# A change to a kernel

A Trainium2 kernel in raw Bass. Each change is traced through the code before it is run; then its result is given, and at the end why.

## The inputs

From the reference program:

~~~python
kernel_name = 'mk_recurrent_d2_jaxref_r8_9d55b3'
~~~

The reference program's inputs, by name, type and shape:

~~~text
L0_attn_x: float32 [1, 2048, 128]
L0_attn_W: float32 [256, 128]
L0_ffn_conv_w: float32 [128, 128, 3]
L0_ffn_conv_b: float32 [128]
L0_ffn_wqkv: float32 [384, 128]
L0_ffn_bqkv: float32 [384]
L0_ffn_wo: float32 [128, 128]
L0_ffn_bo: float32 [128]
L0_ffn_ln1_g: float32 [128]
L0_ffn_ln1_b: float32 [128]
L0_ffn_gate_w: float32 [128, 8]
L0_ffn_gate_b: float32 [8]
L0_ffn_w1: float32 [8, 128, 512]
L0_ffn_b1: float32 [8, 512]
L0_ffn_w2: float32 [8, 512, 128]
L0_ffn_b2: float32 [8, 128]
L0_ffn_ln2_g: float32 [128]
L0_ffn_ln2_b: float32 [128]
L1_attn_w_norm: float32 [128]
L1_attn_W_in: float32 [512, 128]
L1_attn_W_dt: float32 [256, 256]
L1_attn_b_dt: float32 [256]
L1_attn_W_out: float32 [128, 256]
L1_ffn_Wr: float32 [128, 16]
L1_ffn_br: float32 [16]
L1_ffn_W1: float32 [16, 128, 512]
L1_ffn_W3: float32 [16, 128, 512]
L1_ffn_W2: float32 [16, 512, 128]
L1_ffn_gamma: float32 [16, 128]
L1_ffn_beta: float32 [16, 128]
~~~

## The kernel

This version passes the check below. Parts that the changes do not touch are left out, as marked.

~~~python
from contextlib import ExitStack
import concourse.bass as bass
from concourse import mybir
ALU = mybir.AluOpType
ACT = mybir.ActivationFunctionType
AX = mybir.AxisListType
F32 = mybir.dt.float32
BF16 = mybir.dt.bfloat16
U32 = mybir.dt.uint32
P = 128
N = 2048
T = N // P
CH = 512
C = N // CH
TC = CH // P
EPS = 1e-5
H = 16
DH = P // H
PARTS = 3
# ... lines 20 to 22 left out
RING = 4
VW = 32
E0, F0 = 8, 512
E1, F1 = 16, 512
# ... lines 27 to 32 stand in the diff
for _name, _w in (("ident", P), ("conv", 3 * P), ("qkv", 3 * P), ("gru", 2 * P),
                  ("wo", P), ("gate", E0), ("wr", E1), ("win", 2 * INNER), ("wdt", 2 * INNER),
                  ("wout", 2 * P)):
    MATS[_name] = (_at, _at + _w)
    _at += _w
MATS_W = _at
MATS_1 = MATS["gru"][1]
# ... lines 40 to 46 stand in the diff
ROWS = {}
_at = 0
for _name, _w in (("bv", P), ("bo", P), ("ln2_g", P), ("ln2_b", P),
                  ("gate_b", E0), ("br", E1), ("iota", NT)):
# ... lines 51 to 54 left out
PICK = 32
class Chain:
    def __init__(self, eng, sem):
        self.eng, self.sem, self.base, self.n = eng, sem, 0, 0
    def did(self, ins):
        ins.then_inc(self.sem, 1)
        self.n += 1
    def settle(self):
        self.eng.wait_ge(self.sem, self.base + self.n)
    def step(self, ins):
        self.did(ins)
        self.settle()
# ... lines 67 to 72 left out
        self.banks, self.before, at = steps, {}, 0
# ... lines 74 to 77 left out
    def n(self, step, c=None):
        return self.before[step] + (self.banks[step] if c is None else c + 1)
def bank_of(n):
    return (n - 1) % 8
def build(nc, x, mats, cols, rows, b2, gains, pick, tri, w1, w2, w_all, out):
    with ExitStack() as ctx:
        def sb(name, shape, dt=F32):
            return ctx.enter_context(nc.sbuf_tensor(name, shape, dt))
# ... lines 86 to 92 stand in the diff
        big = sb("big", [P, E1 * W_ALL])
        qf = big[:, 0:N]
        kf = big[:, N:2 * N]
        qparts = big[:, 2 * N:4 * N - N // 2].bitcast(BF16).rearrange("p (a n) -> p a n", a=PARTS)
        kparts = big[:, 4 * N - N // 2:5 * N].bitcast(BF16).rearrange("p (a n) -> p a n", a=PARTS)
        q_ring = big[:, 5 * N:7 * N].bitcast(BF16)
        k_ring = big[:, 7 * N:9 * N].bitcast(BF16)
        probs_f = big[:, 9 * N:11 * N]
# ... lines 101 to 106 left out
        ctx_sb = sb("ctx_sb", [P, T, P])
        mat_sb = sb("mat_sb", [P, MATS_W])
        col_sb = sb("col_sb", [P, COLS_W])
# ... lines 110 to 113 left out
        w1_buf = sb("w1_buf", [P, 2, F0])
# ... lines 115 to 128 left out
        x1 = xn
# ... lines 130 to 133 left out
        gate_parts = sb("gate_parts", [P, T, PARTS * PICK], BF16)
# ... lines 135 to 138 left out
        xn2 = xn
        xn2T = tmpT
        hN = ctx_sb
# ... lines 142 to 146 left out
        y1 = xcT[:, :].rearrange("p (t d) -> p t d", t=T)
        y2 = tmpT[:, :].rearrange("p (t d) -> p t d", t=T)
# ... lines 149 to 156 left out
        top_f = sb("top_f", [P, 2, T])
        wgt = sb("wgt", [P, 2, T])
        hot = w2_buf[:, 0, :].rearrange("p (k t e) -> p k t e", k=2, t=T)
        hot_w = sb("hot_w", [P, T, 2 * E1])
        hot_wT = ctx_sb[0:2 * E1, :, :].rearrange("p t d -> p (t d)")
        mask = sb("mask", [P, T, E1], BF16)
        reset = sb("reset", [P, E1, T])
        n_tiles = sb("n_tiles", [P, E1])
        end = sb("end", [P, E1])
# ... lines 166 to 175 stand in the diff
        y_ring = xnT[:, 0:LOOP * P].rearrange("p (s d) -> p s d", s=LOOP)
# ... lines 177 to 184 stand in the diff
            return mat_sb[:, MATS[name][0]:MATS[name][1]]
        def col(name, i=0):
            return col_sb[:, COLS[name][0] + i:COLS[name][0] + i + 1]
        def row(name):
            return row_sb[:, ROWS[name][0]:ROWS[name][1]]
        ident = mat("ident")
# ... lines 191 to 195 left out
        cols_in = sem("cols_in")
# ... lines 197 to 200 left out
        pool_chain = sem("pool_chain")
# ... lines 202 to 246 left out
        zero_out = sem("zero_out")
# ... lines 248 to 255 left out
        te_set = sem("te_set")
        scattered = sem("scattered")
# ... lines 258 to 262 left out
        s_gated = sem("s_gated")
        xt_in = [sem(f"xt_in{i}") for i in range(4)]
        xt_mm = sem("xt_mm")
# ... lines 266 to 269 left out
        gt_mm = sem("gt_mm")
        gt_act = sem("gt_act")
        yt_mm = sem("yt_mm")
        yt_dve = sem("yt_dve")
# ... lines 274 to 279 stand in the diff
        hot_act = sem("hot_act")
        gain_mm = sem("gain_mm")
        mixed = sem("mixed")
        silu1 = sem("silu1")
        done = sem("done")
        e_mm = sem("e_mm")
        e_act = sem("e_act")
# ... lines 287 to 296 left out
        C_MM = Steps(U=C, O=C, Y=C, G=1, p=C, s=2)
# ... lines 298 to 300 left out
        E_MM = Steps(R=C, S=C)
        D_MM = Steps(A=C, L=1, B=C, U=2 * C, K=1, M=2 * C, Z=2 * C, Y=C)
        D_ACT = Steps(A=C, B=C, U=2 * C, M=2 * C, Z=2 * C)
        D_DVE = Steps(L=1, K=1, Y=C)
        H1B, H3B, GB, XB, YB = 0, 2, 4, 5, 6
# ... lines 306 to 310 left out
        def d_free(eng):
            eng.wait_ge(z_used, 2 * C)
        @block.sync
        def _(sp):
# ... lines 315 to 323 left out
            for par in range(2):
                sp.dma_start(w1_buf[:, par, :], w1[par]).then_inc(w1_in[par], 16)
# ... lines 326 to 332 left out
            def load_head(h, landed):
                at = bass.ds((h % RING) * N, N)
                for a in range(PARTS):
# ... lines 336 to 339 left out
                    sp.dma_start(k_ring[rows_a, at],
                                 parts_dram[1, :, bass.ds(h * DH, DH), :]).then_inc(landed, 16)
            def place_maxima(m):
                sp.wait_ge(mt_copied, m + 1)
                at = (m // C % RING) * N + (m % C) * CH
                sp.dma_start(q_ring[MROW:KS, bass.ds(at, CH)], mT[:, :]).then_inc(m_rows, 16)
# ... lines 346 to 364 left out
            sp.wait_ge(o_used, H)
            sp.wait_ge(c_mm, 1)
            for k in range(4):
                w = E1 * W_ALL // 4
                sp.dma_start(big[:, k * w:(k + 1) * w], w_all[:, k * w:(k + 1) * w]).then_inc(wall_in, 16)
            for e in range(2, E0, 2):
                for par in range(2):
                    sp.wait_ge(h_mm, C * FT * (e + par - 1))
                    sp.dma_start(w1_buf[:, par, :], w1[e + par]).then_inc(w1_in[par], 16)
                    sp.wait_ge(y_mm, C * FT * (e + par - 1))
                    sp.dma_start(w2_buf[:, par, :], w2[e + par]).then_inc(w2_in[par], 16)
# ... lines 376 to 400 stand in the diff
                sp.dma_start(xo[:, c * TC:(c + 1) * TC, :], x_sb[:, c * TC:(c + 1) * TC, :]).then_inc(out_done, 16)
            sp.wait_ge(out_done, 16 * C)
        @block.gpsimd
        def _(pool):
            ch = Chain(pool, pool_chain)
            nc.gpsimd.memset(xnT[:, 0:1], 0.0).then_inc(edges_set, 1)
            pool.wait_ge(edges_set, 1)
            nc.gpsimd.memset(xnT[:, N + 1:N + 2], 0.0).then_inc(edges_set, 1)
# ... lines 409 to 413 left out
            pool.wait_ge(consts_set, 1)
            ch.step(nc.gpsimd.memset(Vh[:, :, :], 0.0))
            ch.step(nc.gpsimd.memset(Vh[:, :, DH:DH + 1], 1.0))
            nc.gpsimd.memset(gate_parts[:, :, :], 0.0).then_inc(consts_set, 1)
# ... lines 418 to 427 stand in the diff
            def split_maxima(m):
                pool.wait_ge(mx_chunk, m + 1)
                ch.step(nc.gpsimd.tensor_tensor(m_parts[:, 0, :], neg_m[:, :], zeros[:, :], ALU.add))
                ch.step(nc.gpsimd.tensor_tensor(m_rest[:, :], neg_m[:, :], m_parts[:, 0, :], ALU.subtract))
                ch.step(nc.gpsimd.tensor_tensor(m_parts[:, 1, :], m_rest[:, :], zeros[:, :], ALU.add))
                ch.step(nc.gpsimd.tensor_tensor(m_rest[:, :], m_rest[:, :], m_parts[:, 1, :], ALU.subtract))
                nc.gpsimd.tensor_tensor(m_parts[:, 2, :], m_rest[:, :], zeros[:, :], ALU.add).then_inc(mp_ready, 1)
# ... lines 435 to 438 left out
            with pool.Fori(1, C) as m:
# ... lines 440 to 442 left out
            with pool.Fori(0, H - 1) as h:
                with pool.Fori(0, C) as c:
                    m = C * (h + 1) + c
                    ch.at(start + 4 * m)
                    pool.wait_ge(mt_ready, m)
# ... lines 448 to 467 stand in the diff
            act.dma_start(mat_sb[:, P:MATS_1], mats[:, P:MATS_1]).then_inc(mats_in, 16)
            act.dma_start(col_sb[:, :], cols[:, :]).then_inc(cols_in, 16)
            act.dma_start(row_sb[:, :], rows.partition_broadcast(P)).then_inc(rows_in, 16)
# ... lines 471 to 475 left out
            nc.scalar.copy(ident_bf[:, :], ident).then_inc(identb_set, 1)
            for c in range(C):
                n = PA_MM.n("T", c)
                act.wait_ge(pa_mm, n)
                nc.scalar.copy(xnT[:, 1 + c * CH:1 + (c + 1) * CH], PS[:, bank_of(n), :]).then_inc(pa_act, 1)
            act.wait_ge(cols_in, 16)
            for c in range(C):
                n = PA_MM.n("X", c)
                act.wait_ge(pa_mm, n)
                nc.scalar.activation(xcT[:, c * CH:(c + 1) * CH], PS[:, bank_of(n), :], ACT.Identity,
                                     bias=col("conv_b")).then_inc(pa_act, 1)
# ... lines 487 to 495 left out
            for c in range(C):
# ... lines 497 to 499 left out
                nc.scalar.activation(sT[:, at], PS[:, bank_of(n), :], ACT.Relu).then_inc(gru_sig, 1)
                nc.scalar.activation(sig_h[:, at], PS[:, bank_of(n), :], ACT.Sigmoid).then_inc(pa_act, 1)
                n = PA_MM.n("GD", 2 * c + 1)
                act.wait_ge(pa_mm, n)
                nc.scalar.activation(gate_z[:, at], PS[:, bank_of(n), :], ACT.Sigmoid).then_inc(gru_sig, 1)
                nc.scalar.activation(gate_c[:, at], PS[:, bank_of(n), :], ACT.Sigmoid, scale=-1.0).then_inc(pa_act, 1)
            def copy_maxima(m):
# ... lines 507 to 509 left out
                nc.scalar.copy(mT[:, :], PS[0:PARTS * TC, MISC, 0:P // 2].bitcast(BF16)).then_inc(mt_copied, 1)
# ... lines 511 to 517 left out
            def copy_output(h):
# ... lines 519 to 521 left out
                nc.scalar.copy(o_sum[:, :], PS[:, PVB, :]).then_inc(o_copied, 1)
# ... lines 523 to 536 left out
            for c in range(C):
                act.wait_ge(c_mm, C_MM.n("U", c))
                nc.scalar.copy(ctxT[:, c * CH:(c + 1) * CH], PS[:, bank_of(C_MM.n("U", c)), :]).then_inc(c_act, 1)
# ... lines 540 to 543 left out
            for c in range(C):
                act.wait_ge(c_mm, C_MM.n("Y", c))
                nc.scalar.activation(x1T[:, c * CH:(c + 1) * CH], PS[:, bank_of(C_MM.n("Y", c)), :], ACT.Identity,
                                     bias=col("ln1_b"), scale=col("ln1_g")).then_inc(c_act, 1)
            act.wait_ge(probs_exp, 1)
            nc.scalar.activation(gate_p[:, :, :], gate_p[:, :, :], ACT.Exp).then_inc(probs_exp, 1)
            for c in range(C):
                act.wait_ge(c_mm, C_MM.n("p", c))
                nc.scalar.copy(pT[:, c * CH:(c + 1) * CH], PS[0:E0, bank_of(C_MM.n("p", c)), :]).then_inc(c_act, 1)
            for c in range(2):
                act.wait_ge(c_mm, C_MM.n("s", c))
                nc.scalar.copy(p_stack[:, c * 2 * CH:(c + 1) * 2 * CH],
                               PS[0:PARTS * PICK, bank_of(C_MM.n("s", c)), :].bitcast(BF16)).then_inc(c_act, 1)
            def rectify(e, c, f):
# ... lines 558 to 561 left out
                act.nop().then_inc(bias_seen, 1)
                nc.scalar.activation(h_relu[:, f % 2, :], PS[:, HB + f % 2, :], ACT.Relu,
                                     bias=col_sb[:, bass.ds(COLS["b1"][0] + e * FT + f, 1)]).then_inc(h_act, 1)
# ... lines 565 to 567 left out
            with act.Fori(1, E0) as e:
                for c in range(C):
                    for f in range(FT):
                        rectify(e, c, f)
# ... lines 572 to 579 stand in the diff
                    .then_inc(ln_std, 1)
            for c in range(C):
                act.wait_ge(norm2, c + 1)
                nc.scalar.activation(x1[:, c * TC:(c + 1) * TC, :], x1[:, c * TC:(c + 1) * TC, :], ACT.Silu)\
# ... lines 584 to 590 left out
            for c in range(C):
                act.wait_ge(d_mm, D_MM.n("A", c))
                nc.scalar.copy(xn2T[:, c * CH:(c + 1) * CH], PS[:, bank_of(D_MM.n("A", c)), :]).then_inc(d_act, 1)
            act.wait_ge(rms_inv, 1)
            act.wait_ge(norm3, T)
            for t in range(T):
                nc.scalar.activation(hN[:, t, :], xn2[:, t, :], ACT.Copy, scale=rms[:, t:t + 1]).then_inc(h_norm, 1)
            act.wait_ge(route_exp, 1)
            nc.scalar.activation(rp[:, :, :], rp[:, :, :], ACT.Exp).then_inc(route_exp, 1)
            for c in range(C):
                act.wait_ge(d_mm, D_MM.n("B", c))
                nc.scalar.activation(hT[:, c * CH:(c + 1) * CH], PS[:, bank_of(D_MM.n("B", c)), :], ACT.Copy,
                                     scale=col("w_norm")).then_inc(d_act, 1)
# ... lines 604 to 609 left out
            for j in range(2):
                for c in range(C):
                    n = D_MM.n("M", j * C + c)
                    act.wait_ge(d_mm, n)
                    if j:
                        act.wait_ge(te_set, 1)
                    nc.scalar.activation(lam[j][:, c * CH:(c + 1) * CH], PS[:, bank_of(n), :], ACT.Sigmoid,
                                         bias=col("b_dt", j)).then_inc(d_act, 1)
            act.wait_ge(pos_set, 1)
            for j in range(2):
                for c in range(C):
# ... lines 621 to 624 left out
                    nc.scalar.activation(z_tmp[c], PS[:, bank_of(n), :], ACT.Silu).then_inc(d_act, 1)
            def copy_slots(n, k):
                act.wait_ge(xt_mm, n + 1)
                if not (isinstance(n, int) and n < 4):
                    act.wait_ge(g_mm, n - 3)
                nc.scalar.copy(xtT[:, k % 4, :], PS[:, XB, 0:P]).then_inc(xt_act, 1)
# ... lines 631 to 635 left out
            def copy_hidden(n, k):
# ... lines 637 to 639 left out
                nc.scalar.copy(hidT[:, k % 2, :], PS[:, GB, :]).then_inc(gt_act, 1)
            def roots(b, half):
                act.wait_ge(y_var, b + 1)
                at = slice(4 * half, 4 * half + 4)
                nc.scalar.activation(y_rstd[:, at], y_rstd[:, at], ACT.Sqrt).then_inc(y_std, 1)
# ... lines 645 to 666 left out
            for c in range(C):
                act.wait_ge(hot_mm, c + 1)
                nc.scalar.copy(hot_wT[:, c * CH:(c + 1) * CH], PS[0:2 * E1, c, :]).then_inc(hot_act, 1)
# ... lines 670 to 674 left out
        def _(dve):
            ch = Chain(dve, dve_chain)
            v = nc.vector
            def norm_stats(buf, c):
# ... lines 679 to 684 left out
                v.tensor_scalar(rstd[:, c * TC:(c + 1) * TC], moments[:, c * TC:(c + 1) * TC, 1], EPS, None,
                                ALU.add).then_inc(ln_var, 1)
            def norm_apply(out_buf, buf, c, calls, tile_done):
                dve.wait_ge(ln_std, C * calls + c + 1)
                ch.step(v.reciprocal(rstd[:, c * TC:(c + 1) * TC], rstd[:, c * TC:(c + 1) * TC]))
                for t in range(c * TC, (c + 1) * TC):
                    v.tensor_scalar(out_buf[:, t, :], buf[:, t, :], moments[:, t, 0:1], rstd[:, t:t + 1],
                                    ALU.subtract, ALU.mult).then_inc(tile_done, 1)
# ... lines 693 to 709 left out
            for c in range(C):
                n = PA_MM.n("V", c)
                dve.wait_ge(pa_mm, n)
                v.tensor_tensor(V[:, c * TC:(c + 1) * TC, :],
                                PS[:, bank_of(n), :].rearrange("p (t d) -> p t d", t=TC),
                                row("bv").unsqueeze(1).broadcast_to([P, TC, P]), ALU.add).then_inc(pa_dve, 1)
# ... lines 716 to 723 left out
            def maxima(m, c, upto=TC, since=0):
                for j in range(since, upto):
                    if j == 0 and not (isinstance(m, int) and m < 2):
                        dve.wait_ge(mx_chunk, m - 1)
                    for half in range(2):
                        dve.wait_ge(mx_ready, 8 * m + 2 * j + half + 1)
# ... lines 730 to 738 left out
            def normalise(h):
                dve.wait_ge(ot_ready, h + 1)
                o = PS[:, MISC, :].rearrange("p (i c w) -> p i c w", i=TC, c=C)
                inv = o_inv[:, :].rearrange("p (i c) -> p i c", i=TC)
                ch.step(v.reciprocal(inv, o[:, :, :, DH]))
                v.tensor_tensor(ctx_sb[:, :, bass.ds(h * DH, DH)].rearrange("p (c i) d -> p i c d", c=C),
                                o[:, :, :, 0:DH], inv.unsqueeze(3).broadcast_to([P, TC, C, DH]),
# ... lines 746 to 752 stand in the diff
            with dve.Fori(1, H - 2) as h:
                ch.at(start + h)
                m = C * h + C + 1
                maxima(m, 1)
# ... lines 757 to 774 left out
            for c in range(C + 1):
                if c < C:
                    n = C_MM.n("O", c)
                    dve.wait_ge(c_mm, n)
                    v.tensor_tensor(chunk(x1, c), PS[:, bank_of(n), :].rearrange("p (t d) -> p t d", t=TC),
                                    bc("bo"), ALU.add).then_inc(c_dve, 1)
# ... lines 781 to 785 left out
            v.tensor_tensor(gate_p[:, :, :], PS[:, bank_of(C_MM.n("G")), 0:T * E0].rearrange("p (t e) -> p t e", e=E0),
                            row("gate_b").unsqueeze(1).broadcast_to([P, T, E0]), ALU.add).then_inc(c_dve, 1)
# ... lines 788 to 794 left out
            v.tensor_tensor(gate_p[:, :, :], gate_p[:, :, :], gate_s[:, :].unsqueeze(2).broadcast_to([P, T, E0]),
                            ALU.mult).then_inc(pp_ready, 1)
# ... lines 797 to 804 left out
            dve.nop().then_inc(pp_ready, 1)
# ... lines 806 to 825 left out
            for c in range(C + 1):
                if c < C:
                    dve.wait_ge(e_act, c + 1)
                    norm_stats(x1, c)
                if c > 0:
# ... lines 831 to 833 left out
                    v.tensor_tensor(chunk(x1, c - 1), chunk(x1, c - 1), bc("ln2_b"), ALU.add).then_inc(norm2, 1)
            for c in range(C):
# ... lines 836 to 838 left out
                v.tensor_tensor(chunk(x1, c), chunk(x1, c),
                                PS[:, bank_of(n + C), :].rearrange("p (t d) -> p t d", t=TC),
                                ALU.mult).then_inc(e_dve, 1)
                dve.wait_ge(e_dve, c + 1)
                v.tensor_tensor(chunk(x_sb, c), chunk(x_sb, c), chunk(x1, c), ALU.add).then_inc(x_ready, 1)
# ... lines 844 to 850 left out
            v.tensor_scalar(rms[:, :], rms[:, :], EPS, None, ALU.add).then_inc(rms_sum, 1)
            dve.wait_ge(rms_root, 1)
            v.reciprocal(rms[:, :], rms[:, :]).then_inc(rms_inv, 1)
# ... lines 854 to 856 left out
            v.tensor_tensor(rp[:, :, :], PS[:, bank_of(D_MM.n("L")), 0:T * E1].rearrange("p (t e) -> p t e", e=E1),
                            row("br").unsqueeze(1).broadcast_to([P, T, E1]), ALU.add).then_inc(d_dve, 1)
# ... lines 859 to 877 left out
                ch.did(v.tensor_tensor(hot[:, k, :, :], row("iota")[:, 0:E1].unsqueeze(1).broadcast_to([P, T, E1]),
                                       over_e(top_f[:, k, :]), ALU.is_equal))
            ch.settle()
            v.tensor_tensor(mask[:, :, :], hot[:, 0, :, :], hot[:, 1, :, :], ALU.add).then_inc(mask_set, 1)
# ... lines 882 to 888 left out
            ch.step(v.tensor_scalar(te_thr[:, :], row("iota")[:, 0:T], float(P), None, ALU.mult))
# ... lines 890 to 896 left out
            ch.step(v.tensor_tensor(n_tiles[:, :], end[:, :], n_tiles[:, :], ALU.subtract))
            ch.step(v.scalar_tensor_tensor(upto[:, :, :], n_tiles[:, :].unsqueeze(2).broadcast_to([P, E1, T]), float(P),
                                           upto[:, :, :], ALU.mult, ALU.add))
            v.tensor_tensor(place[:, :, :], upto[:, :, :].rearrange("p e t -> p t e"), kb[:, 0, :, :],
                            ALU.add).then_inc(d_dve, 1)
            dve.wait_ge(d_dve, D_DVE.n("K"))
            for k in range(2):
                ch.did(v.tensor_tensor(hot_w[:, :, k * E1:(k + 1) * E1], hot[:, k, :, :], over_e(wgt[:, k, :]), ALU.mult))
            ch.settle()
# ... lines 906 to 918 stand in the diff
                ch.step(v.tensor_tensor_scan(lam[j][:, :], lam[j][:, :], u[j][:, :], 0.0, ALU.mult, ALU.subtract))
            for j in range(2):
                for c in range(C):
                    dve.wait_ge(d_act, D_ACT.n("Z", j * C + c))
                    v.tensor_tensor(lam[j][:, c * CH:(c + 1) * CH], lam[j][:, c * CH:(c + 1) * CH], z_tmp[c],
                                    ALU.mult).then_inc(z_used, 1)
            for c in range(C):
                n = D_MM.n("Y", c)
                dve.wait_ge(d_mm, n)
                v.tensor_tensor(chunk(s1, c), PS[:, bank_of(n), :].rearrange("p (t d) -> p t d", t=TC),
                                chunk(xn2, c), ALU.add).then_inc(d_dve, 1)
            dve.wait_ge(d_dve, D_DVE.n("Y"))
            dve.nop().then_inc(s_gated, C)
# ... lines 932 to 941 stand in the diff
                ch.did(dve.nop())
                ch.step(v.bn_aggr(y_mom[:, k, :], y_st[:, k, :]))
                if k % 4 == 3:
                    v.tensor_scalar(y_rstd[:, k - 3:k + 1], y_mom[:, k - 3:k + 1, 1], EPS, None, ALU.add)                        .then_inc(y_var, 1)
            def finish_outputs(b, half):
                dve.wait_ge(y_std, b + 1)
                at = slice(4 * half, 4 * half + 4)
                ch.step(v.reciprocal(y_rstd[:, at], y_rstd[:, at]))
                for k in range(4 * half, 4 * half + 4):
                    ch.did(v.tensor_scalar(y_ring[:, k, :], y_ring[:, k, :], y_mom[:, k, 0:1], y_rstd[:, k:k + 1],
                                           ALU.subtract, ALU.mult))
                ch.settle()
                dve.nop().then_inc(y_norm, 1)
            def experts_dve(b, first, last):
                for k in range(LOOP):
                    n = LOOP * b + k
                    if not (last and k == LOOP - 1):
# ... lines 959 to 969 stand in the diff
            start = ch.total()
            with dve.Fori(1, NT // LOOP - 1) as b:
                ch.at(start + (b - 1) * per)
                experts_dve(b, False, False)
                assert ch.n == per, ch.n
            ch.at(start + (NT // LOOP - 2) * per)
            experts_dve(NT // LOOP - 1, False, True)
# ... lines 977 to 983 stand in the diff
                ch.did(v.tensor_tensor(chunk(y2, c), chunk(y2, c), g2, ALU.mult))
                ch.settle()
                ch.step(v.tensor_tensor(chunk(y1, c), chunk(y1, c), chunk(y2, c), ALU.add))
                v.tensor_tensor(chunk(y1, c), chunk(y1, c), shift, ALU.add).then_inc(mixed, 1)
            for c in range(C):
                dve.wait_ge(silu1, c + 1)
                ch.step(v.tensor_tensor(chunk(y1, c), chunk(y1, c), chunk(s1, c), ALU.mult))
                v.tensor_tensor(chunk(x_sb, c), chunk(x_sb, c), chunk(y1, c), ALU.add).then_inc(done, 1)
        @block.tensor
        def _(pe):
            pe.wait_ge(ident_in, 16)
            def transposes(c):
                def mms(bank):
                    for i in range(TC):
                        pe.wait_ge(xn_ready, c * TC + i + 1)
                        last = pe.transpose(bank[:, i * P:(i + 1) * P], xn[:, c * TC + i, :], ident)
                    return last
                return mms
            def conv(c):
                def mms(bank):
                    pe.wait_ge(pa_act, min(c + 2, C))
                    for k in range(3):
                        last = pe.matmul(bank, mat("conv")[:, k * P:(k + 1) * P], xnT[:, c * CH + k:c * CH + k + CH],
# ... lines 1007 to 1012 left out
            def values(c):
                def mms(bank):
                    for i in range(TC):
                        t = c * TC + i
                        last = pe.matmul(bank[:, i * P:(i + 1) * P], xcT[:, t * P:(t + 1) * P],
# ... lines 1018 to 1020 left out
            def first(step, c, mms):
                mms(PS[:, bank_of(PA_MM.n(step, c)), :]).then_inc(pa_mm, 1)
# ... lines 1023 to 1053 left out
            def scores_tile(h, k, i):
                if isinstance(h, int) and h == H - 1 and k > 0:
                    pe.wait_ge(exp_done, (h * T + k - 1) * C + i + 1)
                elif isinstance(h, int) and h == H - 1 and i >= 2:
                    pe.wait_ge(mx_used, 2 * T * H)
                elif not (isinstance(h, int) and h == 0 and k == 0 and i < 2):
                    pe.wait_ge(exp_done, (h * T + k) * C + i - 1)
                pe.matmul(PS[:, scores_bank(h, i), :], k_ring[0:KS, bass.ds(slot(h) + k * P, P)],
                          q_ring[0:KS, bass.ds(slot(h) + i * CH, CH)], start=True, stop=True).then_inc(s_ready, 1)
# ... lines 1063 to 1126 left out
            pe.wait_ge(o_used, H - 1)
            turn_output(H - 1, None)
            pe.wait_ge(o_used, H)
            pe.wait_ge(mx_used, 8 * H * C)
            pe.wait_ge(mats2_in, 16)
            pe.wait_ge(small_in, 64)
            def fill(step, c, mms):
                mms(PS[:, bank_of(C_MM.n(step, c)), :]).then_inc(c_mm, 1)
            def turn_tiles(src, ready=None):
                def mms(bank):
                    for i in range(TC):
                        last = pe.transpose(bank[:, i * P:(i + 1) * P], src(i), ident)
# ... lines 1139 to 1142 left out
            for c in range(C):
                def mms(bank):
                    for i in range(TC):
                        at = slice((c * TC + i) * P, (c * TC + i + 1) * P)
                        pe.matmul(bank[:, i * P:(i + 1) * P], ctxT[:, at], mat("wo"), start=True, stop=False)
                        last = pe.matmul(bank[:, i * P:(i + 1) * P], xcT[:, at], ident, start=False, stop=True)
# ... lines 1149 to 1151 left out
            def gate(c):
                pe.wait_ge(c_act, C_ACT.n("Y", c))
                for t in range(c * TC, (c + 1) * TC):
                    last = pe.matmul(PS[:, bank_of(C_MM.n("G")), t * E0:(t + 1) * E0], x1T[:, t * P:(t + 1) * P],
# ... lines 1156 to 1166 left out
            for c in range(C):
                def mms(bank):
                    for i in range(TC):
                        last = pe.transpose(bank[0:E0, i * P:(i + 1) * P], gate_p[:, c * TC + i, :], ident)
# ... lines 1171 to 1174 left out
            for c in range(2):
                def mms(bank):
                    for i in range(2 * TC):
                        last = pe.transpose(bank[0:PARTS * PICK, i * P // 2:(i + 1) * P // 2].bitcast(BF16),
# ... lines 1179 to 1190 left out
            def hidden(e, par, c, f, loads):
                unit = (e * C + c) * FT + f
                if c == 0 and f == 0:
                    pe.wait_ge(w1_in[par], 16 * loads)
# ... lines 1195 to 1200 left out
            def add_up(e, par, c, f, loads, last):
                unit = (e * C + c) * FT + f
                if c == 0 and f == 0:
                    pe.wait_ge(w2_in[par], 16 * loads)
                pe.wait_ge(h_dve, unit + 1)
                pe.matmul(PS[:, c, :], w2_buf[:, par, f * P:(f + 1) * P], h_wt[:, f, :],
                          start=False, stop=last and f == FT - 1).then_inc(y_mm, 1)
            def experts(pair, final):
                per = C * FT
# ... lines 1210 to 1223 left out
            def fill(step, c, mms):
                mms(PS[:, bank_of(E_MM.n(step, c) + C), :]).then_inc(e_mm, 1)
# ... lines 1226 to 1228 left out
                fill("R", c, turn_tiles(lambda i: ctxT[:, (c * TC + i) * P:(c * TC + i + 1) * P]))
            for c in range(C):
                fill("S", c, turn_tiles(lambda i: sT[:, (c * TC + i) * P:(c * TC + i + 1) * P]))
            def fill(step, c, mms):
                mms(PS[:, bank_of(D_MM.n(step, c)), :]).then_inc(d_mm, 1)
            pe.wait_ge(e_act, C)
            pe.wait_ge(e_dve, C)
            def logits(c):
                pe.wait_ge(d_act, D_ACT.n("A", c))
                for t in range(c * TC, (c + 1) * TC):
                    last = pe.matmul(PS[:, bank_of(D_MM.n("L")), t * E1:(t + 1) * E1], xn2T[:, t * P:(t + 1) * P],
# ... lines 1240 to 1267 left out
            for j in range(2):
                for c in range(C):
                    def mms(bank):
                        for i in range(2):
                            at = (i * 2 + j) * P
                            last = pe.matmul(bank, mat("wdt")[:, at:at + P], u[i][:, c * CH:(c + 1) * CH],
# ... lines 1274 to 1285 left out
            for c in range(C):
                def mms(bank):
                    for i in range(TC):
                        at = slice((c * TC + i) * P, (c * TC + i + 1) * P)
                        for j in range(2):
                            last = pe.matmul(bank[:, i * P:(i + 1) * P], lam[j][:, at],
                                             mat("wout")[:, j * P:(j + 1) * P], start=(j == 0), stop=(j == 1))
                    return last
                pe.wait_ge(z_used, C + c + 1)
                pe.wait_ge(d_act, D_ACT.n("Z", c))
                fill("Y", c, mms)
            def expert(n):
                return pe.value_load(te_i[0:1, bass.ds(n, 1)], min_val=0, max_val=E1 - 1)
            def turn_slots(n, k, loads):
# ... lines 1300 to 1306 stand in the diff
                if not (isinstance(n, int) and n < 2):
                    pe.wait_ge(g_dve, n - 1)
                for b, w in ((H1B, 0), (H3B, F1)):
                    mm = pe.matmul(PS[:, b + k % 2, :], xtT[:, k % 4, :], big[:, bass.ds(e * W_ALL + w, F1)],
                                   start=True, stop=True)
                mm.then_inc(g_mm, 1)
            def turn_hidden(n, k):
                pe.wait_ge(g_dve, n + 1)
                if not (isinstance(n, int) and n == 0):
# ... lines 1316 to 1341 left out
            pe.wait_ge(te_set, 1)
# ... lines 1343 to 1352 left out
            pe.wait_ge(gt_act, NT)
            pe.wait_ge(g_act, NT)
            pe.wait_ge(g_dve, NT)
# ... lines 1356 to 1359 left out
            pe.wait_ge(yt_dve, NT)
            pe.wait_ge(xt_act, NT)
# ... lines 1362 to 1370 left out
def kernel(**inputs):
# ... lines 1372 to 1376 left out
    def tiles(w):
        *lead, k, n = w.shape
        w = w.reshape(*lead, k // P, P, n)
        return np.ascontiguousarray(np.swapaxes(w, -3, -2)).reshape(*lead, P, k // P * n)
    mats = {"gru": g["L0_attn_W"].T, "conv": g["L0_ffn_conv_w"].transpose(1, 2, 0).reshape(P, 3 * P),
            "qkv": g["L0_ffn_wqkv"].T, "ident": np.eye(P, dtype=np.float32), "wo": g["L0_ffn_wo"].T,
            "gate": g["L0_ffn_gate_w"], "wr": g["L1_ffn_Wr"], "win": g["L1_attn_W_in"].T,
            "wdt": tiles(g["L1_attn_W_dt"].T), "wout": tiles(g["L1_attn_W_out"].T)}
    bqkv = g["L0_ffn_bqkv"].reshape(3, P)
# ... lines 1386 to 1392 stand in the diff
    gamma, beta = g["L1_ffn_gamma"], g["L1_ffn_beta"]
    gains = np.zeros((2, E1, 3, P), np.float32)
    gains[0, :, 0], gains[1, :, 1], gains[0, :, 2], gains[1, :, 2] = gamma, gamma, beta, beta
    w_all = np.concatenate([g["L1_ffn_W1"], g["L1_ffn_W3"], tiles(g["L1_ffn_W2"])], axis=2)
    pick = np.zeros((PARTS, PICK, E0, P), np.uint16)
    for e in range(E0):
        pick[:, e, e] = 0x3F80
    arrays = {
        "x": g["L0_attn_x"].reshape(N, P),
# ... lines 1402 to 1420 left out
~~~

## The check

Each version is built for the chip and then run in the instruction-level simulator with its race detector on. The run must end, and the outputs must be finite and agree with the reference within bounds. A version can fail by a data race, a semaphore race, a deadlock, NaN or inf, wrong values, a read of memory that it has not written, or a refusal by the build. The simulator fills memory that was never written with NaN and refuses most reads of bytes that still belong to an earlier tile.

## Change 1, to the kernel above

~~~diff
--- before.py
+++ after.py
@@ -27,6 +27,7 @@
 FT = F0 // P
 LOOP = 8
 NT = LOOP * -(-((2 * N + (P - 1) * E1) // P) // LOOP)
+ROW_W = P + 2
 INNER = 2 * P
 MATS = {}
 _at = 0
@@ -40,7 +41,7 @@
 COLS = {}
 _at = 0
 for _name, _w in (("conv_b", 1), ("bq", 1), ("bk", 1), ("b1", E0 * FT), ("b_dt", 2), ("w_norm", 1),
-                  ("ln1_g", 1), ("ln1_b", 1)):
+                  ("ln1_g", 1), ("ln1_b", 1), ("token", T), ("spare", 1)):
     COLS[_name] = (_at, _at + _w)
     _at += _w
 COLS_W = _at
@@ -86,7 +87,8 @@
         def sem(name):
             return ctx.enter_context(nc.semaphore(name))
         x_sb = sb("x_sb", [P, T, P])
-        xn = sb("xn", [P, T, P])
+        xn_rows = sb("xn_rows", [P, T, ROW_W])
+        xn = xn_rows[:, :, 0:P]
         xnT = sb("xnT", [P, N + 2])
         sT = sb("sT", [P, N])
         xcT = sb("xcT", [P, N])
@@ -166,10 +168,13 @@
         pos = sb("pos", [P, 2, T])
         pos_i = sb("pos_i", [P, 2, T], U32)
         te_thr = sb("te_thr", [P, T])
-        te = sb("te", [1, NT])
+        te = sb("te", [P, NT])
+        other = sb("other", [P, 4])
+        dest = sb("dest", [P, LOOP], U32)
         te_i = sb("te_i", [1, NT], U32)
-        te_cmp = hN[0:1, 0:NT * E1 // P, :].rearrange("p a b -> p (a b)").rearrange("p (t e) -> p t e", e=E1)
-        xt = w1_buf[:, 0, :].rearrange("p (s d) -> p s d", s=4)
+        te_cmp = hN[:, 0:NT * E1 // P, :].rearrange("p a b -> p (a b)").rearrange("p (t e) -> p t e", e=E1)
+        xt = gate_parts[:, :, :].rearrange("p t w -> p (t w)").bitcast(F32)[:, 0:4 * ROW_W]\
+            .rearrange("p (s w) -> p s w", s=4)
         xtT = w1_buf[:, 1, :].rearrange("p (s d) -> p s d", s=4)
         hid = Vo[:, 0:2 * CH].rearrange("p (s f) -> p s f", s=2)
         hidT = w2_buf
@@ -177,8 +182,10 @@
         y_mom = sb("y_mom", [P, LOOP, 2])
         y_st = sb("y_st", [P, LOOP, 6])
         y_rstd = sb("y_rstd", [P, LOOP])
-        xg_dram = nc.dram_tensor("xg_dram", [NT * P, P], F32, kind="Internal").ap()
-        yg_dram = nc.dram_tensor("yg_dram", [NT * P, P], F32, kind="Internal").ap()
+        FILL = NT // 4
+        empty = ctx_sb[:, :, :].rearrange("p t d -> p (t d)")[:, 0:FILL * ROW_W].rearrange("p (n w) -> p n w", w=ROW_W)
+        xg_dram = nc.dram_tensor("xg_dram", [NT * P, ROW_W], F32, kind="Internal").ap()
+        yt_dram = nc.dram_tensor("yt_dram", [3 * N + P, P], F32, kind="Internal").ap()
         PS = ctx.enter_context(nc.psum_tensor("PS", [P, 8, CH], F32))
         parts_dram = nc.dram_tensor("parts_dram", [2, PARTS, P, N], BF16, kind="Internal").ap()
         def mat(name):
@@ -274,6 +281,8 @@
         y_var = sem("y_var")
         y_std = sem("y_std")
         y_norm = sem("y_norm")
+        other_set = sem("other_set")
+        dest_set = sem("dest_set")
         y_out = sem("y_out")
         rows_back = [sem(f"rows_back{c}") for c in range(C)]
         hot_mm = sem("hot_mm")
@@ -376,25 +385,27 @@
             sp.wait_ge(scattered, 16 * 2 * T)
             def load_tile(n, k):
                 sp.dma_start(xt[:, k, :], xg_dram[bass.ds(n * P, P), :]).then_inc(xt_in[k], 16)
-            def store_tiles(b, half):
-                sp.wait_ge(y_norm, b + 1)
-                sp.dma_start(yg_dram[bass.ds(b * 4 * P, 4 * P), :].rearrange("(t p) d -> p t d", p=P),
-                             y_ring[:, 4 * half:4 * half + 4, :]).then_inc(y_out, 16)
-            d_free(sp)
             for k in range(4):
                 load_tile(k, k)
             for k in range(4):
                 sp.wait_ge(xt_mm, k + 1)
+                sp.wait_ge(dest_set, k + 1)
                 load_tile(4 + k, k)
             with sp.Fori(1, NT // LOOP) as b:
                 for half in range(2):
                     for k in range(4):
                         n = LOOP * b + 4 * half + k
                         sp.wait_ge(xt_mm, n - 3)
+                        sp.wait_ge(dest_set, n - 3)
                         load_tile(n, k)
-                    store_tiles(2 * b - 2 + half, half)
-            for half in range(2):
-                store_tiles(NT // 4 - 2 + half, half)
+            d_free(sp)
+            sp.wait_ge(s_gated, C)
+            sp.wait_ge(y_out, 16 * NT)
+            for c in range(C):
+                for k, y in enumerate((y1, y2)):
+                    at = k * N + c * CH
+                    sp.dma_start(y[:, c * TC:(c + 1) * TC, :],
+                                 yt_dram[at:at + CH, :].rearrange("(t p) d -> p t d", p=P)).then_inc(rows_back[c], 16)
             xo = out.rearrange("(t p) d -> p t d", p=P)
             for c in range(C):
                 sp.wait_ge(done, c + 1)
@@ -418,10 +429,12 @@
             pool.wait_ge(consts_set, 2)
             ch.step(nc.gpsimd.memset(reset[:, :, :], 1.0))
             ch.step(nc.gpsimd.memset(reset[:, :, 0:1], 0.0))
-            ch.step(nc.gpsimd.memset(ctx_sb[:, :, :], 0.0))
-            for k in range(NT // T):
-                pool.dma_start(xg_dram.rearrange("(p n) d -> p (n d)", p=P)[:, k * N:(k + 1) * N],
-                               ctx_sb[:, :, :].rearrange("p t d -> p (t d)")).then_inc(zero_out, 16)
+            ch.step(nc.gpsimd.memset(empty[:, :, :], 0.0))
+            pool.wait_ge(cols_in, 16)
+            ch.step(nc.gpsimd.tensor_copy(empty[:, :, P:P + 1], col("spare").unsqueeze(1).broadcast_to([P, FILL, 1])))
+            for k in range(NT // FILL):
+                pool.dma_start(xg_dram.rearrange("(n p) d -> p n d", p=P)[:, k * FILL:(k + 1) * FILL, :],
+                               empty[:, :, :]).then_inc(zero_out, 16)
             def copy_values(h):
                 pool.wait_ge(consts_set, 1)
                 nc.gpsimd.tensor_copy(Vh[:, :, 0:DH], V[:, :, bass.ds(h * DH, DH)]).then_inc(v_ready, 1)
@@ -448,20 +461,25 @@
                     split_maxima(m)
                 pool.wait_ge(pv_done, (h + 1) * T)
                 copy_values(h + 1)
-            pool.wait_ge(zero_out, 16 * (NT // T))
+            pool_total = start + 4 * C * H
+            pool.wait_ge(zero_out, 16 * (NT // FILL))
             pool.wait_ge(pos_set, 1)
             for t in range(T):
                 for k in range(2):
                     pool.indirect_dma_start(xg_dram[:, :], bass.IndirectOffsetOnAxis(ap=pos_i[:, k, t:t + 1], axis=0),
-                                            xn2[:, t, :], None).then_inc(scattered, 16)
-            d_free(pool)
-            pool.wait_ge(s_gated, C)
-            pool.wait_ge(y_out, 16 * (NT // 4))
-            for t in range(T):
-                for k, y in enumerate((y1, y2)):
-                    pool.indirect_dma_start(y[:, t, :], None, yg_dram[:, :],
-                                            bass.IndirectOffsetOnAxis(ap=pos_i[:, k, t:t + 1], axis=0))\
-                        .then_inc(rows_back[t // TC], 16)
+                                            xn_rows[:, t, :], None).then_inc(scattered, 16)
+            def scatter_outputs(b, half):
+                pool.wait_ge(y_norm, b + 1)
+                ch.did(pool.nop())
+                for k in range(4 * half, 4 * half + 4):
+                    pool.indirect_dma_start(yt_dram[:, :], bass.IndirectOffsetOnAxis(ap=dest[:, k:k + 1], axis=0),
+                                            y_ring[:, k, :], None).then_inc(y_out, 16)
+            scatter_outputs(0, 0)
+            scatter_outputs(1, 1)
+            with pool.Fori(1, NT // LOOP) as b:
+                for half in range(2):
+                    scatter_outputs(2 * b + half, half)
+            pool.wait_ge(pool_chain, pool_total + NT // 4)
         @block.scalar
         def _(act):
             act.dma_start(ident, mats[:, 0:P]).then_inc(ident_in, 16)
@@ -572,8 +590,9 @@
             act.wait_ge(bias_seen, E0 * C * FT)
             for c in range(C):
                 act.wait_ge(e_mm, E_MM.n("R", c))
-                nc.scalar.copy(x1[:, c * TC:(c + 1) * TC, :].rearrange("p t d -> p (t d)"),
-                               PS[:, bank_of(E_MM.n("R", c) + C), :]).then_inc(e_act, 1)
+                nc.scalar.copy(x1[:, c * TC:(c + 1) * TC, :],
+                               PS[:, bank_of(E_MM.n("R", c) + C), :].rearrange("p (t d) -> p t d", t=TC))\
+                    .then_inc(e_act, 1)
             for c in range(C):
                 act.wait_ge(ln_var, 2 * C + c + 1)
                 nc.scalar.activation(rstd[:, c * TC:(c + 1) * TC], rstd[:, c * TC:(c + 1) * TC], ACT.Sqrt)\
@@ -746,7 +765,7 @@
                                 ALU.mult).then_inc(o_used, 1)
             for m in range(C + 1):
                 maxima(m, m % C)
-            dve.wait_ge(zero_out, 16 * (NT // T))
+            dve.wait_ge(zero_out, 16 * (NT // FILL))
             for c in range(C):
                 maxima(C + 1 + c, (c + 1) % C)
             start = ch.total() - 1
@@ -906,13 +925,18 @@
             for k in range(2):
                 ch.step(v.tensor_tensor(hot[:, k, :, :], hot[:, k, :, :], place[:, :, :], ALU.mult))
                 ch.step(v.tensor_reduce(pos[:, k, :], hot[:, k, :, :], AX.X, ALU.add))
+            dve.wait_ge(cols_in, 16)
+            ch.did(v.tensor_copy(xn_rows[:, :, P:P + 1], col_sb[:, COLS["token"][0]:COLS["token"][1]].unsqueeze(2)))
+            ch.did(v.tensor_copy(xn_rows[:, :, P + 1:P + 2], top_f[:, 0, :].unsqueeze(2)))
+            ch.settle()
             v.tensor_copy(pos_i[:, :, :], pos[:, :, :]).then_inc(pos_set, 1)
             dve.wait_ge(d_act, D_ACT.n("B"))
             dve.wait_ge(d_mm, D_MM.n("B"))
-            ch.step(v.tensor_tensor(te_cmp, row("iota")[0:1, :].unsqueeze(2).broadcast_to([1, NT, E1]),
-                                    end[0:1, :].unsqueeze(1).broadcast_to([1, NT, E1]), ALU.is_ge))
+            ch.step(v.tensor_tensor(te_cmp, row("iota").unsqueeze(2).broadcast_to([P, NT, E1]),
+                                    end[:, :].unsqueeze(1).broadcast_to([P, NT, E1]), ALU.is_ge))
             ch.step(v.tensor_reduce(te[:, :], te_cmp, AX.X, ALU.add))
-            v.tensor_scalar(te_i[:, :], te[:, :], float(E1 - 1), None, ALU.min).then_inc(te_set, 1)
+            ch.step(v.tensor_scalar(te[:, :], te[:, :], float(E1 - 1), None, ALU.min))
+            v.tensor_copy(te_i[:, :], te[0:1, :]).then_inc(te_set, 1)
             dve.wait_ge(d_act, D_ACT.n("M"))
             for j in range(2):
                 ch.step(v.scalar_tensor_tensor(u[j][:, :], lam[j][:, :], 1.0, u[j][:, :], ALU.subtract, ALU.mult))
@@ -932,10 +956,19 @@
             def multiply(n, k):
                 dve.wait_ge(g_act, n + 1)
                 v.tensor_tensor(hid[:, k % 2, :], hid[:, k % 2, :], PS[:, H3B + k % 2, :], ALU.mult).then_inc(g_dve, 1)
+            def find_rows(n, k, loads):
+                dve.wait_ge(xt_in[k % 4], 16 * loads)
+                if k % 4 == 0 and not (isinstance(n, int) and n < LOOP):
+                    dve.wait_ge(y_out, 16 * n - 64)
+                v.tensor_scalar(other[:, k % 4:k % 4 + 1], xt[:, k % 4, P + 1:P + 2], te[:, bass.ds(n, 1)], float(N),
+                                ALU.not_equal, ALU.mult).then_inc(other_set, 1)
+                dve.wait_ge(other_set, n + 1)
+                v.tensor_tensor(dest[:, k % LOOP:k % LOOP + 1], xt[:, k % 4, P:P + 1], other[:, k % 4:k % 4 + 1], ALU.add)\
+                    .then_inc(dest_set, 1)
             def take_output(n, k):
                 dve.wait_ge(yt_mm, n + 1)
                 if k % 4 == 0 and not (isinstance(n, int) and n < LOOP):
-                    dve.wait_ge(y_out, 4 * n - 16)
+                    dve.wait_ge(y_out, 16 * n - 64)
                 v.tensor_copy(y_ring[:, k, :], PS[:, YB + k % 2, 0:P]).then_inc(yt_dve, 1)
                 dve.wait_ge(yt_dve, n + 1)
                 ch.step(v.bn_stats(y_st[:, k, :], y_ring[:, k, :]))
@@ -959,11 +992,15 @@
                         multiply(n + 1, k + 1)
                     if not (first and k == 0):
                         take_output(n - 1, (k - 1) % LOOP)
+                    if not (last and k >= LOOP - 3):
+                        find_rows(n + 3, k + 3, 2 * b + 1 + (k + 3) // 4)
                     if k == 2 and not first:
                         finish_outputs(2 * b - 1, 1)
                     if k == 6:
                         finish_outputs(2 * b, 0)
             dve.wait_ge(te_set, 1)
+            for k in range(3):
+                find_rows(k, k, 1)
             multiply(0, 0)
             experts_dve(0, True, False)
             per = LOOP * 3 + 2 * (1 + 4)
@@ -977,7 +1014,7 @@
             take_output(NT - 1, LOOP - 1)
             finish_outputs(NT // 4 - 1, 1)
             for c in range(C):
-                dve.wait_ge(rows_back[c], 16 * 2 * TC)
+                dve.wait_ge(rows_back[c], 16 * 2)
                 dve.wait_ge(gain_mm, (c + 1) * TC)
                 g1, g2, shift = (PS[:, (c + 1) % 2 * TC:(c + 1) % 2 * TC + TC, i * P:(i + 1) * P] for i in range(3))
                 ch.did(v.tensor_tensor(chunk(y1, c), chunk(y1, c), g1, ALU.mult))
@@ -1300,7 +1337,7 @@
                 pe.wait_ge(xt_in[k % 4], 16 * loads)
                 if not (isinstance(n, int) and n == 0):
                     pe.wait_ge(xt_act, n)
-                pe.transpose(PS[:, XB, 0:P], xt[:, k % 4, :], ident).then_inc(xt_mm, 1)
+                pe.transpose(PS[:, XB, 0:P], xt[:, k % 4, 0:P], ident).then_inc(xt_mm, 1)
             def hidden_slots(n, k):
                 e = expert(n)
                 pe.wait_ge(xt_act, n + 1)
@@ -1386,7 +1423,9 @@
     cols = {"conv_b": g["L0_ffn_conv_b"][:, None], "bq": bqkv[0][:, None], "bk": bqkv[1][:, None],
             "b1": g["L0_ffn_b1"].reshape(E0 * FT, P).T, "b_dt": g["L1_attn_b_dt"].reshape(2, P).T,
             "w_norm": g["L1_attn_w_norm"][:, None], "ln1_g": g["L0_ffn_ln1_g"][:, None],
-            "ln1_b": g["L0_ffn_ln1_b"][:, None]}
+            "ln1_b": g["L0_ffn_ln1_b"][:, None],
+            "token": np.arange(N, dtype=np.float32).reshape(T, P).T,
+            "spare": 2 * N + np.arange(P, dtype=np.float32)[:, None]}
     rows = {"bv": bqkv[2], "bo": g["L0_ffn_bo"],
             "ln2_g": g["L0_ffn_ln2_g"], "ln2_b": g["L0_ffn_ln2_b"], "gate_b": g["L0_ffn_gate_b"],
             "br": g["L1_ffn_br"], "iota": np.arange(NT, dtype=np.float32)}
~~~

### Trace

1. Diff, hunk by hunk.
- Constants: `ROW_W` = 130. (2·2048 + 127·16)//128 = 47, so `NT` = 48.
- Columns: `token` (16 wide) and `spare` (1 wide), with host data at the end of the diff.
- Buffers: `xn` becomes a strided view of `xn_rows`; `te` grows to 128 partitions; `other` and `dest` are new; `te_cmp` covers all partitions; `xt` moves from `w1_buf` to `gate_parts`.
- DRAM: `xg_dram` has 130-wide rows; `yt_dram` replaces `yg_dram`; `empty` and `FILL` = 12 are added.
- Semaphores: `other_set` and `dest_set`.
- SP: reloads of `xt` also wait on `dest_set`; `store_tiles` goes; `d_free(sp)` moves; plain loads into `y1`/`y2` replace the gathers.
- Pool: fill of `empty`, scatters of 130-wide rows, and `scatter_outputs` into `yt_dram` using `dest`.
- ACT: the copy into `x1` becomes 3-D.
- DVE: token and expert columns, `te` on all partitions, `find_rows`, new `y_out` thresholds, `rows_back` 16·2.
- PE: the transpose reads `xt[:, k % 4, 0:P]`.

2. Shapes. `empty` takes 12·130 = 1560 of the 2048 floats of `ctx_sb`. `xt` takes 4·130 = 520 floats of `gate_parts`, which has 16·96 bf16 = 768 floats. `te_cmp` takes 48·16/128 = 6 rows of `hN`. All fit. Named SBUF growth is about 250 bytes per partition, and a full total cannot be formed from the printed lines.

3. Fill. Does it cover `xg_dram`, and do the counts follow? `for k in range(NT // FILL)` runs 4 times, 12 row groups each, 48 groups of 128 rows. Both `zero_out` waits become 16·4 = 64, matching four DMAs. The memset and the spare copy are each a `ch.step`, and the spare copy waits for `cols_in`. Every row therefore holds zeros, a spare index 4096 + p, and expert value 0. Written before read; closed.

4. Scattered rows. Who writes columns 128 and 129 of `xn_rows`? `v.tensor_copy(xn_rows[:, :, P:P + 1], ...)` and the `top_f` copy write them, `ch.settle()` follows, then `pos_set` is raised; Pool waits on `pos_set` before its indirect DMAs. `token` at (p, t) is 128t + p, the row index. Closed.

5. Row targets. `other` is (first expert != tile expert)·2048 and `dest` is token + other. A first-choice row goes to 0..2047 and a second-choice row to 2048..4095. An unused row goes to 4096 + p or 6144 + p; the largest is 6271, and `yt_dram` has 3·2048 + 128 = 6272 rows. In bounds. The read-back uses only rows 0..4095.

6. Could the unused rows collide? Within one DMA each partition has its own row. Two tiles in flight can both hold an unused row at p = 127 with the same target, with nothing ordering their writes. Those bytes are never read. Whether the race detector looks at actual indices of an indirect DMA is not shown, so this remains a possible data race and not a settled one.

7. Pool's chain. `pool_total = start + 4 * C * H` agrees with `ch.at(start + 4 * m)` at m = 64. `scatter_outputs` adds one nop each: 2 before the loop and 2·5 inside, 12 in all, and the last wait adds `NT // 4` = 12. The definition of `start` is on a line left out.

8. `xt` reuse. SP reloads slot k for tile n after `xt_mm` ≥ n − 3 and `dest_set` ≥ n − 3, so both readers of tile n − 4 are done. For tile 4: 1 and 1. For tile 8: 5 and 5. Load counts in `find_rows(n + 3, k + 3, 2 * b + 1 + (k + 3) // 4)`: at b = 0, k = 1, tile 4 expects 2 loads of slot 0, which is right; at k = 5, tile 8 expects 3, also right.

9. `y_out` in `take_output`. At n = 8 the wait is 16·8 − 64 = 64, four DMAs of tiles 0 to 3. `finish_outputs(0, 0)` ran at b = 0, k = 6, and `take_output(8)` runs at b = 1, k = 1, so `y_norm` is already 1. The scatter of tiles 4 to 7 needs `finish_outputs(1, 1)` at b = 1, k = 2, later than this wait, so only those four DMAs can have counted. Closed.

10. The same threshold in `find_rows`, which runs three tiles ahead. Can it be met at that earlier point? The line is `if k % 4 == 0 and not (isinstance(n, int) and n < LOOP): dve.wait_ge(y_out, 16 * n - 64)`.
- Before the loop, tiles 0, 1, 2: n < 8, no wait.
- b = 0, k = 1: tile 4, argument k = 4, n < 8, no wait.
- b = 0, k = 5: tile 8, argument k = 8. 8 % 4 is 0, and 8 < 8 is false, so DVE waits for `y_out` ≥ 64.

11. What raises `y_out` to 64? The only increments printed are in `scatter_outputs`, 16 per DMA; the SP stores that once raised it are removed. The first call, `scatter_outputs(0, 0)`, begins with `pool.wait_ge(y_norm, b + 1)`, so `y_norm` ≥ 1. `y_norm` is raised by `dve.nop().then_inc(y_norm, 1)` at the end of `finish_outputs`. Its first call is `if k == 6: finish_outputs(2 * b, 0)`, so b = 0, k = 6 on the same DVE stream. DVE stands at k = 5 and cannot reach k = 6. `y_out` is 0, Pool waits on `y_norm`, and DVE waits on Pool.

12. Is there an escape? The `experts_dve` body places `find_rows` above both `finish_outputs` calls, and `experts_dve(0, True, False)` is unrolled Python with integer n, so tile 8 really takes the wait. The Trainium skill describes VectorE's queue as strict FIFO, so a later `finish_outputs` cannot pass the wait. At b = 1, k = 1, tile 12 would need 128 while half 1 is only finished at k = 2, so the pattern repeats. The cycle closes on every schedule.

13. Other places. `rows_back` gets two 16-increments per chunk, matching 16·2. `d_free(sp)` still precedes the writes into `y1` and `y2`, and `y_out` ≥ 16·48 precedes their reads of `yt_dram`. `te` on all partitions is written by the chained min before `te_set`, and `find_rows` comes after it on DVE.

14. Weighing. The unused-row overlap in step 6 is possible, but its earliest scatters are issued only after `y_norm` ≥ 1, which is never reached. The circular wait at tile 8 is certain and comes first. The forecast is that DVE, Pool and then SP, PE and ACT stop for ever in the first pass over the expert tiles.

Verdict before the run: it deadlocks (chance of passing: 3 in 100).

### Result

The version deadlocked.

~~~text
DeadlockException: Deadlock detected!
simulate(): machine quiescent with 10 timeline(s) still parked — deadlock:
  Core 0: DVE waits for PL, PL waits for DVE.
  The program has branches, so an instruction said to be still to come may never run.
  Core 0: DVE is stuck at I-3468 (TensorScalarPtr, kernel.py:963): y_out (Sem196) is 0 and must be >= 64. PL I-670 (DMACopy, kernel.py:475) would add 16, but comes 2 instructions after I-667, where PL is stuck; 15 more instructions would add to it.
  Core 0: PL is stuck at I-667 (EventSemaphore, just before kernel.py:475): y_norm (Sem193) is 0 and must be >= 1. DVE I-3493 (EventSemaphore, just before kernel.py:958) would add 1, but comes 15 instructions after I-3468, where DVE is stuck; 5 more instructions would add to it.
  Core 0: PE is stuck at I-7505 (EventSemaphore, just before kernel.py:1355): g_dve (Sem186) is 7 and must be >= 8. DVE I-3472 (TensorTensor, kernel.py:958) would add 1, but comes 2 instructions after I-3468, where DVE is stuck; 16 more instructions would add to it.
  Core 0: SP is stuck at I-8886 (FusedRegOps, just before kernel.py:387): dest_set (Sem195) is 8 and must be >= 9. DVE I-3470 (TensorTensor, kernel.py:966) would add 1, but 
~~~

## Trying a fix

Steps 10 to 12 found this fault: DVE at tile 8 needs `y_out` 64, PL needs `y_norm` 1, and `finish_outputs(0, 0)` comes later on DVE. A repair can place each `find_rows` wait after the `finish_outputs` call that feeds it, keeping the eight slots of `dest` protected.

~~~diff
--- before.py
+++ after.py
@@ -993,12 +993,12 @@
                     if not (first and k == 0):
                         take_output(n - 1, (k - 1) % LOOP)
-                    if not (last and k >= LOOP - 3):
-                        find_rows(n + 3, k + 3, 2 * b + 1 + (k + 3) // 4)
                     if k == 2 and not first:
                         finish_outputs(2 * b - 1, 1)
                     if k == 6:
                         finish_outputs(2 * b, 0)
+                    if not (last and k >= LOOP - 2):
+                        find_rows(n + 2, k + 2, 2 * b + 1 + (k + 2) // 4)
             dve.wait_ge(te_set, 1)
-            for k in range(3):
+            for k in range(2):
                 find_rows(k, k, 1)
             multiply(0, 0)
~~~

Tile 8 is now looked up at k = 6 after `finish_outputs(0, 0)`, and tile 12 at k = 2 after `finish_outputs(1, 1)`; thresholds 64 and 128 are then reachable, and no later scatter can count. Tiles 0 to 47 are each found once. `dest_set` advances later, so the left-out PE order could matter, though the four-slot rings likely leave room. The unordered unused rows of `yt_dram` remain the larger risk of a race. Chance of passing: 66 in 100.

The patched version failed with a data race.

~~~text
RaceCondition: Single-core race (core 0)
WRITE(yt_dram) without proper synchronization with prior op WRITE(yt_dram) that updates y_out to 80, but this WRITE only waited on y_out >= 64. Both are SDMA packets (numbered per (queue, engine) ring, over the whole run, in the order their producers registered them): prior is packet #40 on SWDGE queue 0 (qPoolDynamic) engine 3; current is packet #43 on SWDGE queue 0 (qPoolDynamic) engine 3: same ring (engine 3), but no packet from #40 up to (not including) #43 carries DMB or WB, and a bit on the later packet itself orders nothing before it. Remedy: DMB or WB on the earlier packet (or one betw [cut]
[cut]
~~~

### A second try, on top of the first

The circular wait is gone and the race of step 6 shows. The message sets a `yt_dram` write against the prior write that takes `y_out` to 80. That count is the fifth scatter, tile 4; the later write has waited only for 64, a count that `find_rows` of tile 8 waits on before `y_norm` reaches 2. So it likely belongs to the same half, tile 7 by packets #40 and #43. Change 1 gives every unused row of partition p one `spare` index, 2·2048 + p, so tiles with unused rows there can write the same row, and `scatter_outputs` puts nothing between its DMAs. One ring does not order a write after a write. A repair must order every scatter after all earlier ones, or give each tile its own spare rows. Waiting is smaller, because the four fills share one `empty`.

~~~diff
--- before.py
+++ after.py
@@ -473,4 +473,5 @@
                 ch.did(pool.nop())
                 for k in range(4 * half, 4 * half + 4):
+                    pool.wait_ge(y_out, 64 * b + 16 * (k - 4 * half))
                     pool.indirect_dma_start(yt_dram[:, :], bass.IndirectOffsetOnAxis(ap=dest[:, k:k + 1], axis=0),
                                             y_ring[:, k, :], None).then_inc(y_out, 16)
~~~

Before tile m is scattered, 16·m completions have been counted, so no two writes of `yt_dram` are in flight together. The waits run from 0 to 752, each on earlier Pool scatters alone, so no cycle is added, and the DVE thresholds keep their meaning. The nop count of `pool_chain` is unchanged. The remaining risk is another fault hidden behind this race, for instance an alias on a left-out line or the ordering of `dest` writes. Chance of passing: 77 in 100.

The patched version passed the check.

The patched version passed, so with both patches the cycle and the reported race are gone; it was not run on a chip. The new wait adds more order than needed and gives up the overlap of the scatters; the first patch cut the lead of `find_rows` to two tiles. The second try's "must order every scatter after all earlier ones, or give each tile its own spare rows" is too strong: only tiles whose unused rows share a target need an order or separate targets. "likely leave room" guessed at the left-out PE order.

## Why change 1 failed

A wait that an engine makes must be satisfiable by work that does not stand behind it on the same stream. This comes from the code and the message; the Trainium skill's statement that VectorE's queue is strict FIFO supports it. A chip would hang on the same semaphores (not run).

The runs showed a second fault: this check demands an order between writes to the same DRAM bytes even if nobody reads those bytes. The outputs here do not depend on which write of a spare row lands last, since the read-back takes only rows 0 to 4095. One ring orders a later write after an earlier packet's read, not after its write, and across engines nothing is ordered. The Trainium skill's DMA page gives the completion semaphore as the order that an author has.

Before the change, `find_rows` did not exist, and the reuse wait of `take_output` stood behind the `finish_outputs` call that it needed. The stores went to separate rows of `yg_dram`, so they needed no order among themselves.

The trace in hindsight. The forecast was right. Steps 10 to 12 decided it, and they hold: tile 8 at k = 5, threshold 64, `y_norm` raised only at k = 6.

Step 9 is right about program order, but its wait was never reached in this version, because DVE never got past tile 8's `find_rows`.

Step 6's doubt about unused rows was borne out once the cycle was gone: the first try met a race on `yt_dram`. Step 14 weighed the two rightly, since no scatter into `yt_dram` was issued before the deadlock. In step 5, expert value 0 in an unused row can match tile expert 0; that only selects the lower target. Step 7 rested on a left-out line for `start`; the patched version passed with that count unchanged.

To carry over. When a step is moved ahead in a software pipeline and keeps its buffer-reuse wait, check that no instruction on which that wait depends, directly or through another engine, stands later on the same engine's queue. Check too that padding rows written by several DMAs have targets of their own or an order, even if nobody reads them.
